# A change to a kernel

A Trainium2 kernel in raw Bass. Each change is traced through the code before it is run; then its result is given, and at the end why.

## The inputs

From the reference program:

~~~python
kernel_name = 'mk_metaformer_d1_conv_nchw512_d042e2'
~~~

The reference program's inputs, by name, type and shape:

~~~text
x: float32 [8, 512, 32, 32]
L0_conv_Wq: float32 [512, 512]
L0_conv_bq: float32 [512]
L0_conv_Wk: float32 [512, 512]
L0_conv_bk: float32 [512]
L0_conv_Wv: float32 [512, 512]
L0_conv_bv: float32 [512]
L0_conv_Wo: float32 [512, 512]
L0_conv_bo: float32 [512]
L0_ffn_gate_weight: float32 [512, 16]
L0_ffn_w1: float32 [16, 512, 512]
L0_ffn_b1: float32 [16, 512]
L0_ffn_w2: float32 [16, 512, 512]
L0_ffn_b2: float32 [16, 512]
~~~

## The kernel

This version passes the check below. Parts that the changes do not touch are left out, as marked.

~~~python
from contextlib import ExitStack
import concourse.bass as bass
from concourse import mybir
F32 = mybir.dt.float32
F32R = mybir.dt.float32r
U32 = mybir.dt.uint32
ACT = mybir.ActivationFunctionType
ALU = mybir.AluOpType
AX = mybir.AxisListType
P = 128
B, C, N = 8, 512, 1024
NT = N // P
KC = C // P
H, D = 8, 64
PAIRS = H // 2
E, FF = 16, 512
CAP = N // E * 2
EPS1, EPS2 = 1e-6, 1e-5
UP = 2 * NT
UNITS = PAIRS * UP
BLOCKS = UNITS // 2
QC = 2 * P
RING = NT + PAIRS * 4 + 2 * UNITS
def ring_norm(i):
    return i
def ring_proj(p, r):
    return NT + 4 * p + (2 * (UP * p - 2) if p else 0) + r
def ring_probs(u, c):
    return NT + 4 * min(PAIRS, (u + 2) // UP + 1) + 2 * u + c
def split_weights_dram(nc):
    wqk = nc.dram_tensor("wqk_split", [PAIRS, P, 4, KC, P], F32).ap()
    wv = nc.dram_tensor("wv_split", [P, 2, KC, C], F32).ap()
    return wqk, wv
EARLY_AT = [50, 52, 54, 55, 57, 59]
EARLY_BLOCK = [24, 25, 26, 26, 27, 28]
WRAP = [("norm", 0), ("root", 0), ("t", 4), ("norm", 1), ("n2", 0), ("t", 5), ("norm", 2), ("n2", 1),
        ("t", 6), ("norm", 3), ("n2", 2), ("t", 7), ("norm", 4), ("n2", 3), ("v", 0), ("root", 1), ("norm", 5),
        ("v", 1), ("n2", 4), ("norm", 6), ("v", 2), ("n2", 5), ("norm", 7), ("v", 3), ("n2", 6), ("v", 4),
        ("n2", 7), ("v", 5), ("v", 6), ("v", 7)]
def attention(nc, x, wT, b_row, b_col, gate, out, n2_dram, aff_dram, ident):
    wqk_dram, wv_dram = split_weights_dram(nc)
    with ExitStack() as ctx:
        def sb(name, shape, dt=F32):
            return ctx.enter_context(nc.sbuf_tensor(name, shape, dt))
        def sem(name):
            return ctx.enter_context(nc.semaphore(name))
# ... lines 47 to 53 left out
        V = sb("V", [P, NT, PAIRS, 4, D], F32R)
        prob = sb("prob", [P, 2, N])
        tok = prob[:, :, :].rearrange("p a (s c) -> p (a s) c", c=C)
        PT = sb("PT", [P, 2, 2, NT, QC], F32R)
# ... lines 58 to 61 left out
        oT = sb("oT", [P, KC, N])
        spare = sb("spare", [P, 2, C])
        def res(i):
            return oT[:, i // 2, (i % 2) * C:(i % 2) * C + C] if i < 6 else spare[:, i - 6, :]
        affT = oT[0:E, KC - 1, :]
        tmp = sb("tmp", [P, 3, 2, QC])
        Rs = tmp[:, 0, :, :]
        oL = tmp[:, 1, :, :]
        oH = tmp[:, 2, :, :]
        n2T = tmp[:, 0:2, :, :].rearrange("p a q c -> p a (q c)").rearrange(
            "p a (k t) -> p a k t", k=KC)
        bv_bc = sb("bv_bc", [P, C])
        bo_bc = sb("bo_bc", [P, C])
        bqk = sb("bqk", [P, 2, KC])
        gate_sb = sb("gate_sb", [P, KC, E])
        nmax = sb("nmax", [P, UNITS])
        rsum = sb("rsum", [P, UNITS])
        rinv = sb("rinv", [P, UNITS])
        ones = sb("ones", [P, P])
        rinv_bc = sb("rinv_bc", [P, 2, 2, P])
        stats = sb("stats", [P, 2, NT, 6])
        mv = sb("mv", [P, 2, NT, 2])
        ve = sb("ve", [P, 2, NT])
# ... lines 85 to 94 left out
        S = ctx.enter_context(nc.psum_tensor("S", [P, 2, N], F32))
        ring = ctx.enter_context(nc.psum_tensor("ring", [P, 2, 512], F32))
        O = ctx.enter_context(nc.psum_tensor("O", [P, 2, 512], F32))
# ... lines 98 to 107 left out
        bq_scaled = sem("bq_scaled")
        ones_set = sem("ones_set")
        x_in = [sem(f"x_in{i}") for i in range(2)]
        res_in = [sem(f"res_in{i}") for i in range(2)]
        wv_in = sem("wv_in")
        w0_in = sem("w0_in")
        wqk_in = sem("wqk_in")
# ... lines 115 to 124 left out
        ring_filled = sem("ring_filled")
# ... lines 126 to 132 left out
        xbo = sem("xbo")
        s_filled = sem("s_filled")
        max_done = sem("max_done")
        exp_done = sem("exp_done")
        rinv_done = sem("rinv_done")
        rbc_done = sem("rbc_done")
        pv_read = sem("pv_read")
        pv_done = sem("pv_done")
        o_copied = sem("o_copied")
        o_sum = sem("o_sum")
        o_norm = sem("o_norm")
        os_hi = sem("os_hi")
        os_lo = sem("os_lo")
# ... lines 146 to 156 left out
        sp_passed, pool_passed = sem("sp_passed"), sem("pool_passed")
        dve_passed, pe_passed = sem("dve_passed"), sem("pe_passed")
        block = ctx.enter_context(nc.Block())
        def all_images(engine, image):
            with engine.Fori(0, B - 1) as b:
                image(b, False)
            image(B - 1, True)
        EARLY = 2 * (PAIRS - 1)
        QB = NT // 2
        PIECES = EARLY + QB
        def piece(j):
            if j < EARLY:
                return j // 2, slice(j % 2 * 512, j % 2 * 512 + 512)
            return PAIRS - 1, slice((j - EARLY) * QC, (j - EARLY) * QC + QC)
        def blocks_of_piece(j):
            if j < EARLY:
                return j // 2 * NT + QB + 2 * (j % 2) + 2
            return BLOCKS - QB + (j - EARLY) + 1
        def staged(j, h):
            if j == 0:
                return kd[:, h, :, :].rearrange("p l n -> p (l n)")
            return qs[:, :, :].rearrange("p a n -> p (a n)") if h == 0 else wqk[:, :, :, :].rearrange(
                "p w k c -> p (w k c)")
        def flat(ap):
            return ap.rearrange("p a n -> p (a n)")
# ... lines 182 to 186 left out
        def _(sp):
            def load_x(j):
                for i in range(2):
                    sp.dma_start(xt[:, 4 * i:4 * i + 4, :],
                                 x[j, :, :].rearrange("(i p) c -> p i c", p=P)[:, 4 * i:4 * i + 4, :]
                                 ).then_inc(x_in[i], 16)
            def load_pair(p):
                sp.dma_start(wqk[:, :, :, :].bitcast(F32), wqk_dram[p]).then_inc(wqk_in, 16)
            def load_first_pair():
                sp.dma_start(w0.bitcast(F32), wqk_dram[0]).then_inc(w0_in, 16)
            def duplicate_k(j, p):
                for r in range(2):
                    sp.wait_ge(ring_lo, j * RING + ring_proj(p, r) + 1)
                    cols = slice(r * 512, r * 512 + 512)
                    for odd in range(2):
                        rows, other = slice(D * odd, D * odd + D), slice(D * (1 - odd), D * (1 - odd) + D)
                        sp.dma_start(kd[other, odd, :, cols].bitcast(F32),
                                     kd[rows, odd, :, cols].bitcast(F32)).then_inc(k_dup, 16)
            load_x(0)
            raw = prob[:, :, :].rearrange("p a n -> p (a n)").rearrange("p (k c) -> p k c", k=KC)
            sp.dma_start(raw, wT[2]).then_inc(wv_raw_in, 16)
            sp.dma_start(bqk[:, :, :], b_col).then_inc(consts_in, 16)
            sp.dma_start(bv_bc[:, :], b_row[2:3, :].broadcast_to([P, C])).then_inc(consts_in, 16)
            sp.dma_start(bo_bc[:, :], b_row[3:4, :].broadcast_to([P, C])).then_inc(consts_in, 16)
            sp.dma_start(gate_sb[:, :, :], gate).then_inc(consts_in, 16)
            for j in range(2):
# ... lines 213 to 217 left out
            for p in range(PAIRS):
# ... lines 219 to 223 left out
                for j in range(2):
                    for h in range(2):
                        half = staged(j, h).bitcast(F32).rearrange("p (k c) -> p k c", k=KC)
                        sp.dma_start(wqk_dram[p, :, 2 * j + h, :, :],
                                     half[:, :, p * P:(p + 1) * P]).then_inc(w_out if p else w0_out, 16)
            sp.wait_ge(w_out, 16 * 4 * (PAIRS - 1))
            load_pair(1)
            duplicate_k(0, 0)
            def image(b, last):
                if not last:
                    sp.wait_ge(ring_filled, b * RING + ring_norm(NT - 1) + 1)
                    load_x(b + 1)
                for p in range(1, PAIRS):
                    duplicate_k(b, p)
                    if p < PAIRS - 1 or not last:
                        sp.wait_ge(ring_filled, b * RING + ring_proj(p, 3) + 1)
                        load_pair(p % (PAIRS - 1) + 1)
                src = x[b, :, :].rearrange("(i p) c -> p i c", p=P)
                dst = oT[:, 0:3, :].rearrange("p k (h c) -> p k h c", c=C)
                for k in range(2):
                    sp.wait_ge(os_lo, b * PIECES + 2 * k + 2)
                    sp.dma_start(dst[:, k, :, :], src[:, 2 * k:2 * k + 2, :]).then_inc(res_in[0], 16)
                sp.wait_ge(os_lo, b * PIECES + EARLY)
                sp.dma_start(dst[:, 2, :, :], src[:, 4:6, :]).then_inc(res_in[1], 16)
                sp.dma_start(spare[:, :, :], src[:, 6:8, :]).then_inc(res_in[1], 16)
                if not last:
                    sp.wait_ge(pv_done, b * BLOCKS + BLOCKS)
                    sp.dma_start(wv.bitcast(F32), wv_dram).then_inc(wv_in, 16)
                    load_first_pair()
                rows = out[b, :, :].rearrange("(i p) c -> i p c", p=P)
                n2_rows = n2_dram[b, :, :].rearrange("(i p) c -> i p c", p=P)
                for i in range(NT):
                    sp.wait_ge(t_done, b * NT + i + 1)
                    sp.dma_start(rows[i, :, :], res(i)).then_inc(t_out[i // 4], 16)
                for i in range(NT):
                    sp.wait_ge(norm_done[1], b * NT + i + 1)
                    sp.dma_start(n2_rows[i, :, :], res(i)).then_inc(n2_out, 16)
                if not last:
                    duplicate_k(b + 1, 0)
                sp.wait_ge(affT_copied, b * 2 + 2)
                sp.dma_start(aff_dram[b, :, :], affT).then_inc(aff_out, 16)
                sp.wait_ge(t_out[0], b * (16 * 4) + 16 * 4)
                sp.wait_ge(t_out[1], b * (16 * 4) + 16 * 4)
                sp.wait_ge(n2_out, b * (16 * NT) + 16 * NT)
                sp.wait_ge(aff_out, b * 16 + 16)
                sp.sem_inc(sp_passed, 1)
            all_images(sp, image)
        @block.gpsimd
        def _(pool):
            def low_of_v(j):
                for i in range(NT):
                    pool.wait_ge(v_hi, j * NT + i + 1)
                    src = tok[:, i % 4, :].rearrange("p (a h d) -> p a h d", a=PAIRS, h=2)
                    nc.gpsimd.tensor_tensor(V[:, i, :, 1:3, :], src,
                                            V[:, i, :, 0:4:3, :].bitcast(F32), ALU.subtract).then_inc(v_lo, 1)
            nc.gpsimd.memset(ones[:, :], 1.0).then_inc(ones_set, 1)
            pool.wait_ge(ones_set, 1)
            pool.wait_ge(consts_in, 64)
            low_of_v(0)
            def image(b, last):
                def low_of_output(j, blocks):
                    chunk, cols = piece(j)
                    pool.wait_ge(o_norm, b * BLOCKS + blocks)
                    pool.wait_ge(os_hi, b * PIECES + j + 1)
                    nc.gpsimd.tensor_tensor(oS[:, 1, chunk, cols], oT[:, chunk, cols],
                                            oS[:, 0, chunk, cols].bitcast(F32), ALU.subtract).then_inc(os_lo, 1)
                def add_bo(i):
                    if i % 4 == 0:
                        pool.wait_ge(res_in[i // 4], b * 32 + 32)
                    nc.gpsimd.tensor_tensor(res(i), res(i), bo_bc[:, :], ALU.add).then_inc(xbo, 1)
                for k in range(BLOCKS + 2):
                    if k < BLOCKS:
                        if k >= 3:
                            pool.wait_ge(o_norm, b * BLOCKS + k - 2)
                        pool.wait_ge(rinv_done, b * BLOCKS + k + 1)
                        if k >= 2:
                            pool.wait_ge(pv_done, b * BLOCKS + k - 1)
                        pool.sem_inc(pool_passed, 1)
                        for j in range(2):
                            last_bc = nc.gpsimd.tensor_scalar(rinv_bc[:, k % 2, j, :], ones[:, :],
                                                              rinv[:, 2 * k + j:2 * k + j + 1], None, ALU.mult)
                        last_bc.then_inc(rbc_done, 1)
                    if k >= 2:
                        m = k - 2
                        pair, odd, q = m // NT, m // QB % 2, m % QB
                        rows = slice(D * odd, D * odd + D)
                        if k < BLOCKS:
                            pool.wait_ge(rbc_done, b * BLOCKS + k + 1)
                        elif k == BLOCKS:
                            pool.wait_ge(xbo, b * NT + 4)
                        else:
                            pool.wait_ge(os_lo, b * PIECES + PIECES - 1)
                        pool.wait_ge(o_copied, b * BLOCKS + m + 1)
                        nc.gpsimd.tensor_tensor(oH[rows, m % 2, :], oH[rows, m % 2, :], oL[rows, m % 2, :],
                                                ALU.add).then_inc(o_sum, 1)
                        pool.wait_ge(o_sum, b * BLOCKS + m + 1)
                        nc.gpsimd.tensor_tensor(oT[rows, pair, q * QC:(q + 1) * QC], oH[rows, m % 2, :],
                                                Rs[rows, m % 2, :], ALU.mult).then_inc(o_norm, 1)
                        for j in range(EARLY):
                            if EARLY_BLOCK[j] == k:
                                low_of_output(j, m + 1)
                        if m >= BLOCKS - QB:
                            low_of_output(EARLY + m - (BLOCKS - QB), m + 1)
                        if BLOCKS - 2 <= k < BLOCKS:
                            for i in range(2):
                                add_bo(2 * (k - BLOCKS + 2) + i)
                for i in range(4, NT):
                    add_bo(i)
                if not last:
                    low_of_v(b + 1)
                pool.wait_ge(n2_out, b * (16 * NT) + 16 * NT)
                pool.wait_ge(aff_out, b * 16 + 16)
                pool.sem_inc(pool_passed, 1)
            all_images(pool, image)
        @block.scalar
        def _(act):
            def root(n, count, tiles):
                act.wait_ge(ve_done[n], count + 1)
                nc.scalar.activation(std[:, n, tiles], ve[:, n, tiles], ACT.Sqrt).then_inc(std_done[n], 1)
            def high_of_norm(j, i):
                k = ring_norm(i)
                act.wait_ge(ring_filled, j * RING + k + 1)
                nc.scalar.activation(nT[:, 0, :, i * P:(i + 1) * P],
                                     ring[:, k % 2, :].rearrange("p (k t) -> p k t", k=KC),
                                     ACT.Copy).then_inc(ring_hi, 1)
            def high_of_v(j, i):
                act.wait_ge(v_sum, j * NT + i + 1)
                src = tok[:, i % 4, :].rearrange("p (a h d) -> p a h d", a=PAIRS, h=2)
                nc.scalar.activation(V[:, i, :, 0:4:3, :], src, ACT.Copy).then_inc(v_hi, 1)
            def high_of_proj(j, p, r0=0, r1=4):
                for r in range(r0, r1):
                    k = ring_proj(p, r)
                    act.wait_ge(ring_filled, j * RING + k + 1)
                    cols = slice((r % 2) * 512, (r % 2) * 512 + 512)
                    for odd in range(2):
                        rows = slice(D * odd, D * odd + D)
                        dst = kd[rows, odd, 0, cols] if r < 2 else qs[rows, odd, cols]
                        nc.scalar.activation(dst, ring[rows, k % 2, :], ACT.Identity,
                                             bias=bqk[rows, 1 - r // 2, p:p + 1]).then_inc(ring_hi if odd else even_hi, 1)
            def exponentials(j, s):
                act.wait_ge(max_done, j * UNITS + s + 1)
                nc.scalar.activation(prob[:, s % 2, :], S[:, s % 2, :], ACT.Exp, bias=nmax[:, s:s + 1],
                                     accum_out=rsum[:, s:s + 1]).then_inc(exp_done, 1)
            def high_of_probs(j, u):
                for c in range(2):
                    k = ring_probs(u, c)
                    act.wait_ge(ring_filled, j * RING + k + 1)
                    if u // 2 >= 2 and u % 2 == 0 and c == 0:
                        act.wait_ge(pv_read, j * BLOCKS + u // 2 - 1)
                    nc.scalar.activation(PT[:, 0, u // 2 % 2, 4 * c:4 * c + 4, u % 2 * P:u % 2 * P + P],
                                         ring[:, k % 2, :].rearrange("p (m q) -> p m q", m=4),
                                         ACT.Copy).then_inc(ring_hi, 1)
            def high_of_weights(w):
                raw, hi, _, scale = splits[w]
                nc.scalar.activation(hi, raw, ACT.Copy, scale=scale).then_inc(w_hi, 1)
            act.wait_ge(ones_set, 1)
            nc.scalar.activation(unused[:, :], ones[:, 0:1], ACT.Sqrt)
            act.wait_ge(wv_raw_in, 16)
# ... lines 382 to 396 left out
            act.wait_ge(w0_out, 16 * 4)
            act.wait_ge(w_out, 16 * 4 * (PAIRS - 1))
            high_of_proj(0, 0)
            act.wait_ge(wv_out, 16)
# ... lines 401 to 404 left out
            def image(b, last):
                def high_of_output(j):
                    chunk, cols = piece(j)
                    act.wait_ge(o_norm, b * BLOCKS + blocks_of_piece(j))
                    nc.scalar.activation(oS[:, 0, chunk, cols], oT[:, chunk, cols], ACT.Copy).then_inc(os_hi, 1)
                def copy_output(m):
                    odd = m // QB % 2
                    rows, other = slice(D * odd, D * odd + D), slice(D * (1 - odd), D * (1 - odd) + D)
                    act.wait_ge(pv_done, b * BLOCKS + m + 1)
                    if m >= 2:
                        act.wait_ge(o_norm, b * BLOCKS + m - 1)
                    nc.scalar.activation(Rs[rows, m % 2, :], O[rows, m % 2, QC:2 * QC], ACT.Copy)
                    nc.scalar.activation(oH[rows, m % 2, :], O[rows, m % 2, 0:QC], ACT.Copy)
                    nc.scalar.activation(oL[rows, m % 2, :], O[other, m % 2, 0:QC], ACT.Copy).then_inc(o_copied, 1)
                for s in range(3, UNITS + 1):
                    act.wait_ge(ring_filled, b * RING + ring_probs(s - 3, 1) + 1)
                    exponentials(b, s - 1)
                    if s < UNITS and s % UP == 0:
# ... lines 423 to 448 left out
                def copy_logits(h):
                    act.wait_ge(logits, b * 2 + h + 1)
                    nc.scalar.activation(affT[:, 512 * h:512 * h + 512], O[0:E, h, :], ACT.Copy
                                         ).then_inc(logits_copied, 1)
# ... lines 453 to 475 left out
        def _(dve):
            def low_of_weights(w):
                raw, hi, lo, scale = splits[w]
                dve.wait_ge(w_hi, w + 1)
                nc.vector.scalar_tensor_tensor(out=lo, in0=raw, scalar=scale, in1=hi.bitcast(F32),
                                               op0=ALU.mult, op1=ALU.subtract).then_inc(w_lo, 1)
            def statistics(n, j, i, src):
                nc.vector.bn_stats(stats[:, n, i, :], src).then_inc(stats_done[n], 1)
            def variance(n, count, tiles, done, eps):
                dve.wait_ge(stats_done[n], done)
                dve.sem_inc(dve_passed, 1)
                for i in range(tiles.start, tiles.stop):
                    last_mv = nc.vector.bn_aggr(mv[:, n, i, :], stats[:, n, i, :])
                last_mv.then_inc(mv_done[n], 1)
                dve.wait_ge(mv_done[n], count + 1)
                nc.vector.tensor_scalar(ve[:, n, tiles], mv[:, n, tiles, 1], eps, None, ALU.add
                                        ).then_inc(ve_done[n], 1)
# ... lines 493 to 505 left out
            def normalise(n, i, tile):
                nc.vector.tensor_scalar(tile, tile, mv[:, n, i, 0:1], rstd[:, n, i:i + 1],
                                        ALU.subtract, ALU.mult).then_inc(norm_done[n], 1)
            def low_of_norm(j, i):
                k = ring_norm(i)
                dve.wait_ge(ring_hi, j * RING + k + 1)
                nc.vector.tensor_tensor(nT[:, 1, :, i * P:(i + 1) * P],
                                        ring[:, k % 2, :].rearrange("p (k t) -> p k t", k=KC),
                                        nT[:, 0, :, i * P:(i + 1) * P].bitcast(F32),
                                        ALU.subtract).then_inc(ring_lo, 1)
            def sum_of_v(j, i):
                dve.wait_ge(v_filled, j * NT + i + 1)
                if i >= 4:
                    dve.wait_ge(v_lo, j * NT + i - 3)
                nc.vector.tensor_tensor(tok[:, i % 4, :], O[:, i % 2, :], bv_bc[:, :], ALU.add).then_inc(v_sum, 1)
# ... lines 521 to 538 left out
            def maximum(j, s):
                dve.wait_ge(s_filled, j * UNITS + s + 1)
                nc.vector.tensor_reduce(nmax[:, s:s + 1], S[:, s % 2, :], AX.X, ALU.max, negate=True
                                        ).then_inc(max_done, 1)
# ... lines 543 to 549 left out
            for i in range(NT + 2):
# ... lines 551 to 556 left out
                if i >= 6:
                    sum_of_v(0, i - 6)
            nc.vector.tensor_scalar(bqk[:, 0, :], bqk[:, 0, :], D ** -0.5, None, ALU.mult).then_inc(bq_scaled, 1)
            dve.wait_ge(bq_scaled, 1)
            for i in range(4, NT):
# ... lines 562 to 566 left out
            def image(b, last):
                def tile_t(i):
                    dve.wait_ge(y_filled, b * NT + i + 1)
                    dve.wait_ge(xbo, b * NT + i + 1)
                    nc.vector.tensor_tensor(res(i), S4[:, i % 4, :], res(i), ALU.add).then_inc(t_done, 1)
                    dve.wait_ge(t_done, b * NT + i + 1)
                    statistics(1, b, i, res(i))
                for s in range(2, UNITS + 2):
                    if s < UNITS and s % UP == 0:
                        p = s // UP
                        def next_statistics(r):
                            i = 4 * (p - 1) + r
                            if r == 0:
                                dve.wait_ge(x_in[p - 1], b * 16 + 32)
                            statistics(0, b + 1, i, xt[:, i, :])
# ... lines 582 to 587 left out
                    for c in range(2):
                        k = ring_probs(u, c)
                        here = (u // 2 % 2, slice(4 * c, 4 * c + 4), slice(u % 2 * P, u % 2 * P + P))
                        dve.wait_ge(ring_hi, b * RING + k + 1)
                        nc.vector.tensor_tensor(PT[:, 1, here[0], here[1], here[2]],
                                                ring[:, k % 2, :].rearrange("p (m q) -> p m q", m=4),
# ... lines 594 to 597 left out
                    if u % 2 == 1:
                        dve.wait_ge(exp_done, b * UNITS + u + 1)
                        nc.vector.reciprocal(rinv[:, u - 1:u + 1], rsum[:, u - 1:u + 1]).then_inc(rinv_done, 1)
                if not last:
                    inverse_root(0, b + 1, slice(0, NT))
# ... lines 603 to 646 left out
        def _(pe):
            def products(dst, pairs):
                for n, (l, r) in enumerate(pairs):
                    last_mm = nc.tensor.matmul(dst, l, r, start=(n == 0), stop=(n == len(pairs) - 1))
                return last_mm
            HL = [(0, 0), (0, 1), (1, 0)]
            def turn_norm(j, i, first):
                k = ring_norm(i)
                pe.wait_ge(norm_done[0], j * NT + i + 1)
                if not first or i >= 2:
                    pe.wait_ge(ring_lo, j * RING + k - 1)
                for c in range(KC):
                    last_t = nc.tensor.transpose(ring[:, k % 2, c * P:(c + 1) * P], xt[:, i, c * P:(c + 1) * P], ident)
                last_t.then_inc(ring_filled, 1)
            def project_v(j, i):
                pe.wait_ge(ring_lo, j * RING + ring_norm(i) + 1)
                if i >= 2:
                    pe.wait_ge(v_sum, j * NT + i - 1)
                products(O[:, i % 2, :], [(nT[:, l, c, i * P:(i + 1) * P], wv[:, w, c, :])
                                          for c in range(KC) for l, w in HL]).then_inc(v_filled, 1)
# ... lines 667 to 679 left out
            def scores(j, s):
                odd, i = s // NT % 2, s % NT
                if s % UP == 0:
                    pe.wait_ge(ring_lo, j * RING + ring_proj(s // UP, 3) + 1)
                    pe.wait_ge(k_dup, j * (64 * PAIRS) + 64 * (s // UP) + 64)
                if s >= 2:
                    pe.wait_ge(exp_done, j * UNITS + s - 1)
                for m in range(2):
                    for l in range(2):
                        last_mm = nc.tensor.matmul(S[:, s % 2, 512 * m:512 * m + 512], qs[:, odd, i * P:(i + 1) * P],
                                                   kd[:, odd, l, 512 * m:512 * m + 512],
                                                   start=(l == 0), stop=(l == 1))
                last_mm.then_inc(s_filled, 1)
            def turn_probs(j, u, c):
                k = ring_probs(u, c)
                pe.wait_ge(exp_done, j * UNITS + u + 1)
                pe.wait_ge(ring_lo, j * RING + k - 1)
                for m in range(4):
                    last_t = nc.tensor.transpose(ring[:, k % 2, m * P:(m + 1) * P],
                                                 prob[:, u % 2, (4 * c + m) * P:(4 * c + m + 1) * P], ident)
                last_t.then_inc(ring_filled, 1)
            for i in range(NT):
                turn_norm(0, i, True)
# ... lines 703 to 715 left out
            def image(b, last):
                def product_with_v(m, part):
                    head = m // QB
                    if part == 0:
                        if m == 0:
                            pe.wait_ge(v_lo, b * NT + NT)
                        if m >= 2:
                            pe.wait_ge(o_copied, b * BLOCKS + m - 1)
                        pe.wait_ge(ring_lo, b * RING + ring_probs(2 * m + 1, 1) + 1)
                    for t in range(2 * part, 2 * part + 2):
                        for l in range(2):
                            last_mm = nc.tensor.matmul(
                                O[:, m % 2, 0:QC],
                                V[:, t, head // 2, 2 * (head % 2):2 * (head % 2) + 2, :].rearrange("p h d -> p (h d)"),
                                PT[:, l, m % 2, t, :],
                                start=(t + l == 0), stop=(t == NT - 1 and l == 1))
                    if part == 3:
                        last_mm.then_inc(pv_read, 1)
                def inverse_sums(m):
                    pe.wait_ge(rbc_done, b * BLOCKS + m + 1)
                    for j in range(2):
                        last_t = nc.tensor.transpose(O[:, m % 2, QC + j * P:QC + (j + 1) * P],
                                                     rinv_bc[:, m % 2, j, :], ident)
                    last_t.then_inc(pv_done, 1)
                def turn_and_multiply(u, m, half):
                    for c in range(2):
                        if m >= 0:
                            product_with_v(m, 2 * half + c)
                        turn_probs(b, u, c)
                    if m >= 0 and half == 1:
                        inverse_sums(m)
                def project_out(i, part):
                    if part == 0:
                        pe.wait_ge(os_lo, b * PIECES + EARLY)
                        if i < 4:
                            pe.wait_ge(exp_done, b * UNITS + UNITS - 1 + i // 2)
                        else:
                            pe.wait_ge(t_done, b * NT + i - 3)
                    else:
                        pe.wait_ge(os_lo, b * PIECES + EARLY + i // 2 + 1)
                    for c in range(KC - 1) if part == 0 else [KC - 1]:
                        for n, (l, w) in enumerate(HL):
                            last_mm = nc.tensor.matmul(S4[:, i % 4, :], oS[:, l, c, i * P:(i + 1) * P], wo[:, w, c, :],
                                                       start=(c + n == 0), stop=(c == KC - 1 and n == 2))
                    if part == 1:
                        last_mm.then_inc(y_filled, 1)
                for s in range(3, UNITS):
                    m, half = (s - 5) // 2, (s - 5) % 2
                    if s % UP == 0:
# ... lines 765 to 767 left out
                        turn_probs(b, s - 2, 0)
                        product_with_v(m, 2)
                        product_with_v(m, 3)
                        inverse_sums(m)
                        turn_probs(b, s - 2, 1)
                        scores(b, s)
                    else:
# ... lines 775 to 779 left out
                project_out(1, 0)
                product_with_v(BLOCKS - 2, 2)
                product_with_v(BLOCKS - 2, 3)
                inverse_sums(BLOCKS - 2)
                project_out(2, 0)
                for part in range(4):
                    product_with_v(BLOCKS - 1, part)
                inverse_sums(BLOCKS - 1)
                project_out(0, 1)
                project_out(1, 1)
                project_out(3, 0)
                project_out(2, 1)
                project_out(3, 1)
                for kind, i in WRAP:
# ... lines 794 to 798 left out
                    if kind == "v" and not last:
                        if i == 0:
                            pe.wait_ge(wv_in, b * 16 + 16)
                            pe.wait_ge(o_copied, b * BLOCKS + BLOCKS)
                        project_v(b + 1, i)
                def turn_n2(i):
                    pe.wait_ge(norm_done[1], b * NT + i + 1)
                    if i >= 2:
                        pe.wait_ge(n2_copied, b * NT + i - 1)
                    for c in range(KC):
                        last_t = nc.tensor.transpose(S4[:, 2 + i % 2, c * P:(c + 1) * P],
                                                     res(i)[:, c * P:(c + 1) * P], ident)
                    last_t.then_inc(n2_filled, 1)
                if not last:
                    project_pair(b + 1, 0, 0, 3)
# ... lines 814 to 816 left out
                if last:
                    pe.wait_ge(o_copied, b * BLOCKS + BLOCKS)
                else:
                    project_pair(b + 1, 0, 3, 4)
# ... lines 821 to 849 left out
def program(nc, out, x, wT, b_row, b_col, gate, w1, w2, b1, b2):
    n2 = nc.dram_tensor("n2_rows", [B, N, C], F32).ap()
    aff = nc.dram_tensor("affinities", [B, E, N], F32).ap()
    with ExitStack() as ctx:
        ident = ctx.enter_context(nc.sbuf_tensor("ident", [P, P], F32))
        idx = ctx.enter_context(nc.sbuf_tensor("idx", [P, E * B], U32))
        gates = ctx.enter_context(nc.sbuf_tensor("gates", [P, E * B], F32))
        ident_made = ctx.enter_context(nc.semaphore("ident_made"))
        with nc.Block() as block:
            @block.gpsimd
            def _(pool):
                nc.gpsimd.memset(ident[:, :], 0.0).then_inc(ident_made, 1)
                pool.wait_ge(ident_made, 1)
                nc.gpsimd.affine_select(out=ident[:, :], in_=ident[:, :], compare_op=ALU.not_equal, fill=1.0,
                                        base=0, pattern=[[-1, P]], channel_multiplier=1).then_inc(ident_made, 1)
                pool.wait_ge(ident_made, 2)
# ... lines 866 to 868 left out
def experts(nc, aff_dram, w1, w2, b1, b2, out_rows, n2_rows, ident, idx, gates):
    STEPS = CAP // 8
    G = 4
    COLS = G * CAP
    with ExitStack() as ctx:
        def sb(name, shape, dt=F32):
            return ctx.enter_context(nc.sbuf_tensor(name, shape, dt))
        def sem(name):
            return ctx.enter_context(nc.semaphore(name))
# ... lines 878 to 895 left out
        xr = ctx.enter_context(nc.psum_tensor("xr", [P, 2, 512], F32))
        p1 = ctx.enter_context(nc.psum_tensor("p1", [P, 2, 512], F32))
        p2 = ctx.enter_context(nc.psum_tensor("p2", [P, 4, 512], F32))
# ... lines 899 to 923 left out
        WCH = 2 * KC
        def every_expert(engine, expert):
            expert(0, 0, False)
            expert(1, 1, False)
            with engine.Fori(1, E // 2 - 1) as twos:
                expert(2 * twos, 0, False)
                expert(2 * twos + 1, 1, False)
            expert(E - 2, 0, False)
            expert(E - 1, 1, True)
        def started(e, g, n):
            return type(e) is not int or e > 0 or g > 0 or n >= 0
        @block.sync
        def _(sp):
            def load(e, k):
                sp.dma_start(wraw[:, 0:KC, :], w1[e]).then_inc(w_in, 16)
                sp.dma_start(wraw[:, KC:2 * KC, :], w2[e]).then_inc(w_in, 16)
                sp.dma_start(b1s[:, k, :], b1[e]).then_inc(b12_in[k], 16)
                sp.dma_start(b2s[:, k, :], b2[e].broadcast_to([P, C])).then_inc(b12_in[k], 16)
# ... lines 942 to 954 left out
            def columns(e, k):
                nc.gpsimd.tensor_copy(idxc[:, k, :], idx[:, bass.ds(e * B, B)])
                nc.gpsimd.tensor_copy(gatec[:, k, :], gates[:, bass.ds(e * B, B)]).then_inc(cols_made, 1)
            def gather(k, g):
                for j in range(G):
                    pool.indirect_dma_start(
                        out=xg[:, g, j, :], out_offset=None, in_=n2_rows,
                        in_offset=bass.IndirectOffsetOnAxis(ap=idxc[:, k, G * g + j:G * g + j + 1], axis=0),
                    ).then_inc(gathered[g], 16)
            def scatter(e, k, g):
                for j in range(G):
                    pool.wait_ge(y_done, e * (2 * G) + G * g + j + 1)
                    if type(e) is not int or e > 0:
                        pool.wait_ge(added[G * g + j], e * 16)
                    pool.sem_inc(pool_passed2, 1)
                    pool.indirect_dma_start(
                        out=out_rows, out_offset=bass.IndirectOffsetOnAxis(ap=idxc[:, k, G * g + j:G * g + j + 1], axis=0),
                        in_=y[:, g, j, :], in_offset=None, compute_op=ALU.add,
                    ).then_inc(added[G * g + j], 16)
# ... lines 974 to 1003 left out
            def turn(v, g, j):
                act.wait_ge(xr_filled, v * G + j + 1)
                nc.scalar.activation(xT[:, g, 0, :, j * P:(j + 1) * P],
                                     xr[:, j % 2, :].rearrange("p (k t) -> p k t", k=KC),
                                     ACT.Copy).then_inc(xr_hi, 1)
# ... lines 1009 to 1039 left out
            def split_chunk(e, k, c):
                if c == 0:
                    dve.wait_ge(w_in, e * 32 + 32)
                nc.vector.tensor_copy(ws[:, k, 0, c, :], wraw[:, c, :]).then_inc(ws_hi, 1)
                dve.wait_ge(ws_hi, e * WCH + c + 1)
                nc.vector.tensor_tensor(ws[:, k, 1, c, :], wraw[:, c, :], ws[:, k, 0, c, :].bitcast(F32),
                                        ALU.subtract).then_inc(ws_lo, 1)
            def turn(v, g, j):
                dve.wait_ge(xr_hi, v * G + j + 1)
                nc.vector.tensor_tensor(xT[:, g, 1, :, j * P:(j + 1) * P],
                                        xr[:, j % 2, :].rearrange("p (k t) -> p k t", k=KC),
                                        xT[:, g, 0, :, j * P:(j + 1) * P].bitcast(F32),
                                        ALU.subtract).then_inc(xr_lo, 1)
# ... lines 1053 to 1108 left out
        def _(pe):
            HL = [(0, 0), (0, 1), (1, 0)]
            def products(dst, pairs):
                for n, (l, r) in enumerate(pairs):
                    last = nc.tensor.matmul(dst, l, r, start=(n == 0), stop=(n == len(pairs) - 1))
                return last
            def turn(e, v, g, j):
                if j == 0:
                    pe.wait_ge(gathered[g], e * (16 * G) + 16 * G)
                if type(v) is not int or v > 0 or j >= 2:
                    pe.wait_ge(xr_lo, v * G + j - 1)
                for c in range(KC):
                    last = nc.tensor.transpose(xr[:, j % 2, c * P:(c + 1) * P], xg[:, g, j, c * P:(c + 1) * P],
                                               ident)
                last.then_inc(xr_filled, 1)
# ... lines 1124 to 1156 left out
_OUT = "out_dram"
def kernel(**inputs):
# ... lines 1159 to 1163 left out
    def chunks(w):
        return w.reshape(*w.shape[:-2], KC, P, w.shape[-1]).swapaxes(-3, -2)
# ... lines 1166 to 1178 left out
    d = {k: nc.dram_tensor(k, v.shape, F32, kind="ExternalInput").ap() for k, v in arrays.items()}
    out = nc.dram_tensor(_OUT, (B, N, C), F32, kind="ExternalOutput").ap()
# ... lines 1181 to 1184 left out
~~~

## The check

Each version is built for the chip and then run in the instruction-level simulator with its race detector on. The run must end, and the outputs must be finite and agree with the reference within bounds. A version can fail by a data race, a semaphore race, a deadlock, NaN or inf, wrong values, a read of memory that it has not written, or a refusal by the build. The simulator fills memory that was never written with NaN and refuses most reads of bytes that still belong to an earlier tile.

## Change 1, to the kernel above

~~~diff
--- before.py
+++ after.py
@@ -37,8 +37,10 @@
         ("t", 6), ("norm", 3), ("n2", 2), ("t", 7), ("norm", 4), ("n2", 3), ("v", 0), ("root", 1), ("norm", 5),
         ("v", 1), ("n2", 4), ("norm", 6), ("v", 2), ("n2", 5), ("norm", 7), ("v", 3), ("n2", 6), ("v", 4),
         ("n2", 7), ("v", 5), ("v", 6), ("v", 7)]
+RES_TILES = {5: [6, 7], 26: [0], 27: [1, 2], 28: [3, 4], 29: [5]}
 def attention(nc, x, wT, b_row, b_col, gate, out, n2_dram, aff_dram, ident):
     wqk_dram, wv_dram = split_weights_dram(nc)
+    rinv_rows = nc.dram_tensor("rinv_rows", [BLOCKS, QC], F32).ap()
     with ExitStack() as ctx:
         def sb(name, shape, dt=F32):
             return ctx.enter_context(nc.sbuf_tensor(name, shape, dt))
@@ -64,12 +66,10 @@
         def res(i):
             return oT[:, i // 2, (i % 2) * C:(i % 2) * C + C] if i < 6 else spare[:, i - 6, :]
         affT = oT[0:E, KC - 1, :]
-        tmp = sb("tmp", [P, 3, 2, QC])
-        Rs = tmp[:, 0, :, :]
-        oL = tmp[:, 1, :, :]
-        oH = tmp[:, 2, :, :]
-        n2T = tmp[:, 0:2, :, :].rearrange("p a q c -> p a (q c)").rearrange(
-            "p a (k t) -> p a k t", k=KC)
+        Rs = sb("Rs", [P, 4, QC])
+        oHL = sb("oHL", [P, 2, QC])
+        oS2 = sb("oS2", [P, 2, QC])
+        n2T = Rs[:, :, :].rearrange("p (a b) c -> p a (b c)", a=2).rearrange("p a (k t) -> p a k t", k=KC)
         bv_bc = sb("bv_bc", [P, C])
         bo_bc = sb("bo_bc", [P, C])
         bqk = sb("bqk", [P, 2, KC])
@@ -77,8 +77,7 @@
         nmax = sb("nmax", [P, UNITS])
         rsum = sb("rsum", [P, UNITS])
         rinv = sb("rinv", [P, UNITS])
-        ones = sb("ones", [P, P])
-        rinv_bc = sb("rinv_bc", [P, 2, 2, P])
+        ones = sb("ones", [P, 1])
         stats = sb("stats", [P, 2, NT, 6])
         mv = sb("mv", [P, 2, NT, 2])
         ve = sb("ve", [P, 2, NT])
@@ -108,7 +107,9 @@
         bq_scaled = sem("bq_scaled")
         ones_set = sem("ones_set")
         x_in = [sem(f"x_in{i}") for i in range(2)]
-        res_in = [sem(f"res_in{i}") for i in range(2)]
+        res_in = [sem(f"res_in{i}") for i in range(4)]
+        rinv_out = sem("rinv_out")
+        Rs_in = [sem(f"Rs_in{i}") for i in range(4)]
         wv_in = sem("wv_in")
         w0_in = sem("w0_in")
         wqk_in = sem("wqk_in")
@@ -135,10 +136,9 @@
         max_done = sem("max_done")
         exp_done = sem("exp_done")
         rinv_done = sem("rinv_done")
-        rbc_done = sem("rbc_done")
-        pv_read = sem("pv_read")
         pv_done = sem("pv_done")
         o_copied = sem("o_copied")
+        o_shift = sem("o_shift")
         o_sum = sem("o_sum")
         o_norm = sem("o_norm")
         os_hi = sem("os_hi")
@@ -233,19 +233,39 @@
                 if not last:
                     sp.wait_ge(ring_filled, b * RING + ring_norm(NT - 1) + 1)
                     load_x(b + 1)
-                for p in range(1, PAIRS):
-                    duplicate_k(b, p)
-                    if p < PAIRS - 1 or not last:
-                        sp.wait_ge(ring_filled, b * RING + ring_proj(p, 3) + 1)
-                        load_pair(p % (PAIRS - 1) + 1)
                 src = x[b, :, :].rearrange("(i p) c -> p i c", p=P)
                 dst = oT[:, 0:3, :].rearrange("p k (h c) -> p k h c", c=C)
-                for k in range(2):
+                def load_residual(k):
+                    if k == 3:
+                        sp.dma_start(spare[:, :, :], src[:, 6:8, :]).then_inc(res_in[k], 16)
+                        return
                     sp.wait_ge(os_lo, b * PIECES + 2 * k + 2)
-                    sp.dma_start(dst[:, k, :, :], src[:, 2 * k:2 * k + 2, :]).then_inc(res_in[0], 16)
-                sp.wait_ge(os_lo, b * PIECES + EARLY)
-                sp.dma_start(dst[:, 2, :, :], src[:, 4:6, :]).then_inc(res_in[1], 16)
-                sp.dma_start(spare[:, :, :], src[:, 6:8, :]).then_inc(res_in[1], 16)
+                    sp.sem_inc(sp_passed, 1)
+                    sp.dma_start(dst[:, k, :, :], src[:, 2 * k:2 * k + 2, :]).then_inc(res_in[k], 16)
+                def spread_inverse(m):
+                    row = rinv_rows[m:m + 1, :]
+                    odd = m // QB % 2
+                    sp.wait_ge(rinv_done, b * BLOCKS + m + 1)
+                    sp.dma_start(row.rearrange("a (u p) -> p (a u)", p=P), rinv[:, 2 * m:2 * m + 2],
+                                 allow_slow_non_contiguous=True).then_inc(rinv_out, 16)
+                    sp.wait_ge(rinv_out, b * (16 * BLOCKS) + 16 * m + 16)
+                    sp.sem_inc(sp_passed, 1)
+                    if m >= 4:
+                        sp.wait_ge(o_norm, b * BLOCKS + m - 3)
+                    sp.dma_start(Rs[D * odd:D * odd + D, m % 4, :], row.broadcast_to([D, QC])
+                                 ).then_inc(Rs_in[m % 4], 16)
+                for m in range(BLOCKS):
+                    if m % NT == NT - 1 and m < BLOCKS - 1:
+                        p = m // NT + 1
+                        duplicate_k(b, p)
+                        if p < PAIRS - 1 or not last:
+                            sp.wait_ge(ring_filled, b * RING + ring_proj(p, 3) + 1)
+                            load_pair(p % (PAIRS - 1) + 1)
+                    spread_inverse(m)
+                    if m == 2:
+                        load_residual(3)
+                    if m in (26, 27, 29):
+                        load_residual((26, 27, 29).index(m))
                 if not last:
                     sp.wait_ge(pv_done, b * BLOCKS + BLOCKS)
                     sp.dma_start(wv.bitcast(F32), wv_dram).then_inc(wv_in, 16)
@@ -277,7 +297,6 @@
                     nc.gpsimd.tensor_tensor(V[:, i, :, 1:3, :], src,
                                             V[:, i, :, 0:4:3, :].bitcast(F32), ALU.subtract).then_inc(v_lo, 1)
             nc.gpsimd.memset(ones[:, :], 1.0).then_inc(ones_set, 1)
-            pool.wait_ge(ones_set, 1)
             pool.wait_ge(consts_in, 64)
             low_of_v(0)
             def image(b, last):
@@ -288,47 +307,41 @@
                     nc.gpsimd.tensor_tensor(oS[:, 1, chunk, cols], oT[:, chunk, cols],
                                             oS[:, 0, chunk, cols].bitcast(F32), ALU.subtract).then_inc(os_lo, 1)
                 def add_bo(i):
-                    if i % 4 == 0:
-                        pool.wait_ge(res_in[i // 4], b * 32 + 32)
+                    pool.wait_ge(res_in[i // 2], b * 16 + 16)
                     nc.gpsimd.tensor_tensor(res(i), res(i), bo_bc[:, :], ALU.add).then_inc(xbo, 1)
-                for k in range(BLOCKS + 2):
-                    if k < BLOCKS:
-                        if k >= 3:
-                            pool.wait_ge(o_norm, b * BLOCKS + k - 2)
-                        pool.wait_ge(rinv_done, b * BLOCKS + k + 1)
-                        if k >= 2:
-                            pool.wait_ge(pv_done, b * BLOCKS + k - 1)
+                def tiles_added(m):
+                    return sum(len(v) for k, v in RES_TILES.items() if k <= m)
+                def pieces_split(m):
+                    return sum(k - 2 < m for k in EARLY_BLOCK) + max(0, m - (BLOCKS - QB))
+                for m in range(BLOCKS):
+                    pair, odd, q = m // NT, m // QB % 2, m % QB
+                    rows, other = slice(D * odd, D * odd + D), slice(D * (1 - odd), D * (1 - odd) + D)
+                    if m:
+                        pool.wait_ge(o_norm, b * BLOCKS + m)
                         pool.sem_inc(pool_passed, 1)
-                        for j in range(2):
-                            last_bc = nc.gpsimd.tensor_scalar(rinv_bc[:, k % 2, j, :], ones[:, :],
-                                                              rinv[:, 2 * k + j:2 * k + j + 1], None, ALU.mult)
-                        last_bc.then_inc(rbc_done, 1)
-                    if k >= 2:
-                        m = k - 2
-                        pair, odd, q = m // NT, m // QB % 2, m % QB
-                        rows = slice(D * odd, D * odd + D)
-                        if k < BLOCKS:
-                            pool.wait_ge(rbc_done, b * BLOCKS + k + 1)
-                        elif k == BLOCKS:
-                            pool.wait_ge(xbo, b * NT + 4)
-                        else:
-                            pool.wait_ge(os_lo, b * PIECES + PIECES - 1)
-                        pool.wait_ge(o_copied, b * BLOCKS + m + 1)
-                        nc.gpsimd.tensor_tensor(oH[rows, m % 2, :], oH[rows, m % 2, :], oL[rows, m % 2, :],
-                                                ALU.add).then_inc(o_sum, 1)
-                        pool.wait_ge(o_sum, b * BLOCKS + m + 1)
-                        nc.gpsimd.tensor_tensor(oT[rows, pair, q * QC:(q + 1) * QC], oH[rows, m % 2, :],
-                                                Rs[rows, m % 2, :], ALU.mult).then_inc(o_norm, 1)
-                        for j in range(EARLY):
-                            if EARLY_BLOCK[j] == k:
-                                low_of_output(j, m + 1)
-                        if m >= BLOCKS - QB:
-                            low_of_output(EARLY + m - (BLOCKS - QB), m + 1)
-                        if BLOCKS - 2 <= k < BLOCKS:
-                            for i in range(2):
-                                add_bo(2 * (k - BLOCKS + 2) + i)
-                for i in range(4, NT):
-                    add_bo(i)
+                    for i in RES_TILES.get(m, []):
+                        add_bo(i)
+                    if m in RES_TILES:
+                        pool.wait_ge(xbo, b * NT + tiles_added(m))
+                        pool.sem_inc(pool_passed, 1)
+                    if pieces_split(m):
+                        pool.wait_ge(os_lo, b * PIECES + pieces_split(m))
+                        pool.sem_inc(pool_passed, 1)
+                    pool.wait_ge(o_copied, b * BLOCKS + m + 1)
+                    pool.sem_inc(pool_passed, 1)
+                    nc.gpsimd.tensor_copy(oS2[rows, m % 2, :], oHL[other, m % 2, :]).then_inc(o_shift, 1)
+                    pool.wait_ge(o_shift, b * BLOCKS + m + 1)
+                    nc.gpsimd.tensor_tensor(oHL[rows, m % 2, :], oHL[rows, m % 2, :], oS2[rows, m % 2, :],
+                                            ALU.add).then_inc(o_sum, 1)
+                    pool.wait_ge(o_sum, b * BLOCKS + m + 1)
+                    pool.wait_ge(Rs_in[m % 4], b * (4 * BLOCKS) + 16 * (m // 4) + 16)
+                    nc.gpsimd.tensor_tensor(oT[rows, pair, q * QC:(q + 1) * QC], oHL[rows, m % 2, :],
+                                            Rs[rows, m % 4, :], ALU.mult).then_inc(o_norm, 1)
+                    for j in range(EARLY):
+                        if EARLY_BLOCK[j] == m + 2:
+                            low_of_output(j, m + 1)
+                    if m >= BLOCKS - QB:
+                        low_of_output(EARLY + m - (BLOCKS - QB), m + 1)
                 if not last:
                     low_of_v(b + 1)
                 pool.wait_ge(n2_out, b * (16 * NT) + 16 * NT)
@@ -369,7 +382,7 @@
                     k = ring_probs(u, c)
                     act.wait_ge(ring_filled, j * RING + k + 1)
                     if u // 2 >= 2 and u % 2 == 0 and c == 0:
-                        act.wait_ge(pv_read, j * BLOCKS + u // 2 - 1)
+                        act.wait_ge(pv_done, j * BLOCKS + u // 2 - 1)
                     nc.scalar.activation(PT[:, 0, u // 2 % 2, 4 * c:4 * c + 4, u % 2 * P:u % 2 * P + P],
                                          ring[:, k % 2, :].rearrange("p (m q) -> p m q", m=4),
                                          ACT.Copy).then_inc(ring_hi, 1)
@@ -408,14 +421,10 @@
                     act.wait_ge(o_norm, b * BLOCKS + blocks_of_piece(j))
                     nc.scalar.activation(oS[:, 0, chunk, cols], oT[:, chunk, cols], ACT.Copy).then_inc(os_hi, 1)
                 def copy_output(m):
-                    odd = m // QB % 2
-                    rows, other = slice(D * odd, D * odd + D), slice(D * (1 - odd), D * (1 - odd) + D)
                     act.wait_ge(pv_done, b * BLOCKS + m + 1)
                     if m >= 2:
                         act.wait_ge(o_norm, b * BLOCKS + m - 1)
-                    nc.scalar.activation(Rs[rows, m % 2, :], O[rows, m % 2, QC:2 * QC], ACT.Copy)
-                    nc.scalar.activation(oH[rows, m % 2, :], O[rows, m % 2, 0:QC], ACT.Copy)
-                    nc.scalar.activation(oL[rows, m % 2, :], O[other, m % 2, 0:QC], ACT.Copy).then_inc(o_copied, 1)
+                    nc.scalar.activation(oHL[:, m % 2, :], O[:, m % 2, 0:QC], ACT.Copy).then_inc(o_copied, 1)
                 for s in range(3, UNITS + 1):
                     act.wait_ge(ring_filled, b * RING + ring_probs(s - 3, 1) + 1)
                     exponentials(b, s - 1)
@@ -567,7 +576,7 @@
             def image(b, last):
                 def tile_t(i):
                     dve.wait_ge(y_filled, b * NT + i + 1)
-                    dve.wait_ge(xbo, b * NT + i + 1)
+                    dve.wait_ge(xbo, b * NT + (2 if i >= 6 else i + 3))
                     nc.vector.tensor_tensor(res(i), S4[:, i % 4, :], res(i), ALU.add).then_inc(t_done, 1)
                     dve.wait_ge(t_done, b * NT + i + 1)
                     statistics(1, b, i, res(i))
@@ -730,20 +739,12 @@
                                 PT[:, l, m % 2, t, :],
                                 start=(t + l == 0), stop=(t == NT - 1 and l == 1))
                     if part == 3:
-                        last_mm.then_inc(pv_read, 1)
-                def inverse_sums(m):
-                    pe.wait_ge(rbc_done, b * BLOCKS + m + 1)
-                    for j in range(2):
-                        last_t = nc.tensor.transpose(O[:, m % 2, QC + j * P:QC + (j + 1) * P],
-                                                     rinv_bc[:, m % 2, j, :], ident)
-                    last_t.then_inc(pv_done, 1)
+                        last_mm.then_inc(pv_done, 1)
                 def turn_and_multiply(u, m, half):
                     for c in range(2):
                         if m >= 0:
                             product_with_v(m, 2 * half + c)
                         turn_probs(b, u, c)
-                    if m >= 0 and half == 1:
-                        inverse_sums(m)
                 def project_out(i, part):
                     if part == 0:
                         pe.wait_ge(os_lo, b * PIECES + EARLY)
@@ -768,7 +769,6 @@
                         turn_probs(b, s - 2, 0)
                         product_with_v(m, 2)
                         product_with_v(m, 3)
-                        inverse_sums(m)
                         turn_probs(b, s - 2, 1)
                         scores(b, s)
                     else:
@@ -780,11 +780,9 @@
                 project_out(1, 0)
                 product_with_v(BLOCKS - 2, 2)
                 product_with_v(BLOCKS - 2, 3)
-                inverse_sums(BLOCKS - 2)
                 project_out(2, 0)
                 for part in range(4):
                     product_with_v(BLOCKS - 1, part)
-                inverse_sums(BLOCKS - 1)
                 project_out(0, 1)
                 project_out(1, 1)
                 project_out(3, 0)
~~~

### Trace

1. The diff, in order.
   - `RES_TILES` and DRAM `rinv_rows` [32, 256] are added.
   - `tmp` becomes `Rs` [P,4,256], `oHL` [P,2,256] and `oS2` [P,2,256]; `n2T` becomes a view of `Rs`.
   - `ones` shrinks to [P,1] and `rinv_bc` goes.
   - `res_in` grows to four; `rinv_out`, four `Rs_in` and `o_shift` come; `rbc_done` and `pv_read` go.
   - SP gains `load_residual` and `spread_inverse` inside a loop over m that also carries `duplicate_k`.
   - Pool loses its `ones_set` wait; its block loop is rewritten.
   - ACT waits `pv_done` for PT reuse and makes one O copy.
   - DVE changes its `xbo` counts.
   - PE loses `inverse_sums`; `pv_done` moves to the last matmul.

2. Space. Old bytes per partition: `tmp` 6144, `rinv_bc` 2048, `ones` 512. New: 4096 + 2048 + 2048 + 4. The sum falls by 508 bytes. Six more semaphores are needed; the total is not printed.

3. Values in `Rs`. `row.rearrange("a (u p) -> p (a u)", p=P)` has shape [128,2], as has `rinv[:, 2 * m:2 * m + 2]`. Row element u*128+p is rinv[p, 2m+u]. PT columns are `u % 2 * P`, so block m has units 2m and 2m+1 in that order. The broadcast gives each of 64 partitions the 256 inverses, which matches `oHL[rows, m % 2, :]`. The 4-byte runs are slow, one descriptor each, but 256 of them are far under the HWDGE limit. The keyword `allow_slow_non_contiguous` is not otherwise shown; nothing printed contradicts it.

4. Does the second DMA read the DRAM row too early? The Trainium skill says DMAs on one queue are not ordered and only the full completion count is. `sp.wait_ge(rinv_out, ... + 16 * m + 16)` sits between; m=0 waits 16, m=31 waits 512, the next image starts at 512. One write is in flight at a time, so the count is unambiguous. Reuse of a row in the next image follows Pool's `Rs_in` wait, `o_norm`, `os_lo`, PE, `t_done`, which SP waits for.

5. `Rs` slots. m=4 waits `o_norm` 1, so block 0 has read slot 0; m=31 waits 28, block 27, slot 3. `Rs_in[m % 4]` gets 8 increments of 16 per image, 128 = 4*BLOCKS; m=30 waits 16*7+16 = 128 on slot 2. Each slot has one DMA in flight.
   For m<4 no `o_norm` is waited, and the same bytes served as `n2T` in the image before. SP has passed `affT_copied` b*2+2 by then, and the logits read `n2T` before that copy. In the other direction, `n2T` is filled after `norm_done[1]`, behind `t_done`, `os_lo` and every `o_norm`. The filling lines are left out, but `turn_n2` shows that gate.

6. Pool block body. m=0: waits `o_copied` 1, copies `oHL[other]` (64..127) to `oS2[rows]` (0..63), waits `o_shift` 1, adds, waits `o_sum` 1 and `Rs_in[0]` 16, multiplies. Is the shift legal? Both operands are SBUF, each with a 64-partition dim 0 starting at 0 or 64. The skill warns that Pool cores do not order each other's writes when another core's partitions are read; the source here is ACT-written behind `o_copied`, and the result is read after `o_shift`. The add and multiply take both inputs from the same rows. For m=4 rows are 64..127 and the low part is in 0..63, as V slots 2:4 put low before high for odd heads.

7. `oHL` and `oS2` reuse. `copy_output(m)` waits `o_norm` ≥ m-1, so block m-2 has finished its slot, and that block's shift preceded its `o_norm`. `oS2` slot m%2 is rewritten after Pool's `o_norm` ≥ m wait. Across images, `low_of_output(9)` waits `o_norm` 32 on Pool, and ACT's `high_of_output(9)` waits `blocks_of_piece(9)` = 28+3+1 = 32.

8. PE and PSUM. PV(m) in bank m%2 waits `o_copied` ≥ m-1, block m-2. The copy waits `pv_done` on the last matmul, an engine-attached increment. PT reuse: u=4 waits `pv_done` 1, block 0. All `inverse_sums` calls in the printed code go with the definition, and `rbc_done` has no printed waiter left.

9. Residual counts. `xbo` order is tiles 6,7 (m=5), 0, 1,2, 3,4, 5; cumulative 2,3,5,7,8. `tile_t(0)` waits 3, `tile_t(5)` 8, `tile_t(6)` 2; each covers its tile. `add_bo(i)` waits `res_in[i // 2]` b*16+16; index 3 is `spare`, issued after m=2. `pieces_split`: m=23 gives 1, m=25 gives 4, m=27 gives 6, m=29 gives 7, equal to the `os_lo` increments already issued.
   Chunk k is overwritten after `os_lo` 2k+2, and `low_of_output` follows `os_hi`, so both readers of `oT` are done.

10. Is the early `spare` load safe? At the previous image's end SP waits `t_out`, `n2_out` and `affT_copied`; the last follows the PE reads of `res(6)` and `res(7)`. For image 0, any setup use of `spare` lies in unprinted lines.

11. Deadlock? Pool at m=28 waits `res_in[2]`, which SP issues after `spread_inverse(29)`. That needs `rinv_done` 30, so unit 59, at PE s=61 with block 28. PV(28) needs `o_copied` 27; `copy_output(26)` needs `o_norm` 25. ACT's `copy_output(28)` needs `o_norm` 27. Pool has given 28 before it stalls, and `os_lo` 6 came at m=26. SP's own `o_norm` demand there is 26. At m=27 tile 2 needs SP past `spread_inverse(27)`, unit 55: `o_norm` 24 and `os_lo` 4, given at m=24. At m=26 tile 0 needs unit 53 and `os_lo` 2.
   SP's `duplicate_k(b, 1)` stands before `spread_inverse(7)`. The spreads before it need units up to 13 and `o_norm` 3, all ahead of scores(16), and the projection at s=16 needs no later spread. For p=3, spread 22 needs `o_norm` 19, block 18, at PE s=41..42. No cycle shows.

12. `rinv` is rewritten one image later, behind the chain from `rinv_out` to `t_done`. `ones` column 0 still serves ACT's `unused` activation behind `ones_set`.

13. Weighing: the riskiest new access is the `Rs` DMA over `n2T` bytes and earlier blocks; `sp.wait_ge(o_norm, b * BLOCKS + m - 3)` and the `affT_copied` wait close it. The remaining doubt is unprinted users of `spare`, and the DMA keyword. The forecast is a pass.

Verdict before the run: it passes the check (chance of passing: 79 in 100).

### Result

The version passed the check. It also gave the right result on a Trainium2 chip.

## Why change 1 passed

A near version failed with a data race:

~~~text
RaceCondition: Serialization hazard (Pool instruction with Q7 core 0 reading SBUF partitions 64-79 then Pool instruction with Q7 core 4 reading SBUF partitions 64-79): the earlier instruction is Pool instruction #32 and engine Pool is only synchronized with Pool instructions through #31 when the current instruction issues; two Q7 cores both reading, or both writing, the same 16 SBUF partitions at the same time can corrupt data and hang the Pool engine (seen on trn2 hardware). Make the Pool engine wait for the earlier instruction's completion before it issues the current one.
Earlier instruction:
[cut]
~~~

From that version to this one:

~~~diff
--- before.py
+++ after.py
@@ -310,9 +310,22 @@
                     pool.wait_ge(res_in[i // 2], b * 16 + 16)
                     nc.gpsimd.tensor_tensor(res(i), res(i), bo_bc[:, :], ALU.add).then_inc(xbo, 1)
+                def tiles_added(m):
+                    return sum(len(v) for k, v in RES_TILES.items() if k <= m)
+                def pieces_split(m):
+                    return sum(k - 2 < m for k in EARLY_BLOCK) + max(0, m - (BLOCKS - QB))
                 for m in range(BLOCKS):
                     pair, odd, q = m // NT, m // QB % 2, m % QB
                     rows, other = slice(D * odd, D * odd + D), slice(D * (1 - odd), D * (1 - odd) + D)
+                    if m:
+                        pool.wait_ge(o_norm, b * BLOCKS + m)
+                        pool.sem_inc(pool_passed, 1)
                     for i in RES_TILES.get(m, []):
                         add_bo(i)
+                    if m in RES_TILES:
+                        pool.wait_ge(xbo, b * NT + tiles_added(m))
+                        pool.sem_inc(pool_passed, 1)
+                    if pieces_split(m):
+                        pool.wait_ge(os_lo, b * PIECES + pieces_split(m))
+                        pool.sem_inc(pool_passed, 1)
                     pool.wait_ge(o_copied, b * BLOCKS + m + 1)
                     pool.sem_inc(pool_passed, 1)
~~~

The fragile place is Pool's block loop, where half-partition and full-partition instructions alternate. The settled rule counts the Q7 cores from the operand's start partition. With `rows` at 64..127, core 0 reads partitions 64-79; in the full-width `add_bo`, core 4 reads them. The message states the deciding rule: two cores both reading, or both writing, the same 16 partitions at once can corrupt data and hang Pool, so the earlier instruction must complete first.

In the near version nothing held `add_bo` at m=5 behind the previous block's multiply; at m=26, 27 and 29 the `o_norm` wait in the `low_of_output` before it did. The likely first pair is block 4's multiply (`odd` is 1) and `add_bo(6)` at m=5. The order, core 0 then core 4, fits, and so does "only synchronized" through #31: `o_sum` covers the add but not the multiply after it.

Now `pool.wait_ge(o_norm, b * BLOCKS + m)` stands before `add_bo`. The `xbo` and `os_lo` waits, with counts from `tiles_added(m)` and `pieces_split(m)`, close the reverse order: a full-width instruction, then the next shift starting at 0 or 64. Within a block, `o_shift` and `o_sum` already separate the instructions. The original loop had matching waits on `o_norm`, `rbc_done`, `xbo` and `os_lo`. What each added wait prevents alone is not run.

The trace in hindsight. The forecast was right. The real risk was never raised, though: step 6 took from the Pool warning only reads of data another core wrote, not two cores touching the same partitions. Step 7 used the `o_norm` wait for `oS2` reuse only, and step 9 recounted `pieces_split` (1, 4, 6, 7) without asking why Pool waits for its own work. Step 13 named the `Rs` DMA as riskiest. The recounts in steps 2, 5, 9 and 11 hold. Steps 5 and 10 leaned partly on left-out lines. The result settles that the build accepts `allow_slow_non_contiguous`, that the semaphores fit and that the early `spare` load causes no failure in this run.

To carry over. When a change mixes Pool instructions starting at partition 64 with full-width ones, map each operand's cores from its start partition and check that a completion wait separates neighbours that put different cores on the same 16 partitions, even when both only read.
